# A change to a kernel

A Trainium2 kernel in raw Bass. Each change is traced through the code before it is run; then its result is given, and at the end why.

## The inputs

From the reference program:

~~~python
kernel_name = 'mk_macaron_d2_jaxref_r8_5c6e75'
~~~

The reference program's inputs, by name, type and shape:

~~~text
L0_attn_x: float32 [8, 512, 128]
L0_attn_A: float32 [32, 32]
L0_attn_Bm: float32 [32, 32]
L0_attn_C: float32 [128, 32]
L0_attn_D: float32 [128]
L0_attn_W_in: float32 [32, 128]
L0_attn_b_in: float32 [32]
L0_ffn_gate_w: float32 [8, 128]
L0_ffn_w1: float32 [8, 128, 512]
L0_ffn_b1: float32 [8, 512]
L0_ffn_w2: float32 [8, 512, 128]
L0_ffn_b2: float32 [8, 128]
L1_attn_w_qkv: float32 [128, 384]
L1_attn_w_out: float32 [128, 128]
L1_ffn_ln_gamma: float32 [128]
L1_ffn_ln_beta: float32 [128]
L1_ffn_mu: float32 [128, 16, 16]
L1_ffn_scale: float32 [1]
L1_ffn_w1: float32 [16, 128, 32]
L1_ffn_b1: float32 [16, 32]
L1_ffn_w2: float32 [16, 32, 128]
L1_ffn_b2: float32 [16, 128]
~~~

## The kernel

This version passes the check below. Parts that the changes do not touch are left out, as marked.

~~~python
from contextlib import ExitStack
import concourse.bass as bass
import numpy as np
from concourse import mybir
F32 = mybir.dt.float32
BF16 = mybir.dt.bfloat16
I32 = mybir.dt.int32
ALU = mybir.AluOpType
ACT = mybir.ActivationFunctionType
AX = mybir.AxisListType
P = 128
B, S, D = 8, 512, 128
T = B * S // P
TB = S // P
N = 32
NJ = P // N
LEVELS = 9
E, F = 8, 512
FC = F // P
ROWS = T + E - 1
ME, MS, MH = 16, 16, 32
SLOTS = ME * MS
MG = P // MH
H, DH = 16, 8
Q_PART, K_PART = (0, 0, 1, 0, 2, 1), (0, 1, 0, 2, 0, 1)
STACK = DH * len(Q_PART)
E_AT = (0, 512, 1024, 896)
E_LEN = 1280
BIG = 1e30
ONE_ONE = float(np.array([0x3F803F80], np.uint32).view(np.float32)[0])
AHEAD = 6
NOWHERE = 8192
EPS = 1e-5
C_ID, C_EM, C_TILE, C_TCOL, C_P1, C_TRI, C_IOTA, C_ONE = 0, 128, 384, 423, 455, 456, 584, 712
C_ALL = C_ONE + 256
R_COS, R_SIN, R_MQ, R_MK, R_ALL = 0, S, 2 * S, 2 * S + P, 2 * S + 2 * P
def shape_constants():
    c = np.zeros((P, C_ALL), np.float32)
    p = np.arange(P)
    c[:, C_ID:C_ID + P] = np.eye(P)
    c[:, C_EM:C_EM + E * T] = np.repeat(np.arange(E) - E, T)
    c[:, C_TILE:C_TILE + ROWS] = np.arange(ROWS)
    c[:, C_TCOL:C_TCOL + T] = np.arange(T)
    c[:, C_P1] = p + 1
    c[:, C_TRI:C_TRI + P] = p[:, None] < p[None, :]
    c[:, C_IOTA:C_IOTA + P] = p
    c[:, C_ONE:C_ONE + 256] = 1.0
    return c
def rotary_constants():
    c = np.zeros((P, R_ALL), np.float32)
    inv_freq = (1.0 / np.float32(10000.0) ** (np.arange(0, DH, 2, dtype=np.float32) / DH)).astype(np.float32)
    freqs = np.arange(S, dtype=np.float32)[None, :] * inv_freq[:, None]
    dim = (np.arange(P) // (H // 2)) % DH % (DH // 2)
    c[:, R_COS:R_COS + S] = np.cos(freqs)[dim]
    upper = (np.arange(P) // (H // 2)) % DH >= DH // 2
    c[:, R_SIN:R_SIN + S] = np.sin(freqs)[dim] * np.where(upper, 1, -1)[:, None]
    p = np.arange(P)
    c[:, R_MQ:R_MQ + P] = np.where(p[None, :] > p[:, None], -BIG, 0)
    c[:, R_MK:R_MK + P] = np.where(p[:, None] > p[None, :], -BIG, 0)
    return c
def later(i):
    return not isinstance(i, int) or i > 0
def peeled(engine, start, stop, body):
    body(start)
    with engine.Fori(start + 1, stop) as i:
        body(i)
class Chain:
    def __init__(self, engine, sem, n=0):
        self.engine, self.sem, self.n = engine, sem, n
    def mark(self, instruction):
        instruction.then_inc(self.sem, 1)
        self.n += 1
    def sync(self):
        self.engine.wait_ge(self.sem, self.n)
    def __call__(self, instruction):
        self.mark(instruction)
        self.sync()
def build(nc, a, consts, rotary, out, xhat_dram, yrow_dram, stages="fsf"):
    ctx = ExitStack()
    with ctx:
        def sb(name, shape, dt=F32):
            return ctx.enter_context(nc.sbuf_tensor(name, shape, dt))
        def sem(name):
            return ctx.enter_context(nc.semaphore(name))
        psum = ctx.enter_context(nc.psum_tensor("psum", [P, 8 * 512], F32))
# ... lines 86 to 102 left out
        def carve(area, at, shape, dt=F32):
            n = int(np.prod(shape)) * (2 if dt == BF16 else 4) // 4
            v = area[:, at:at + n]
            if dt != F32:
                v = v.bitcast(dt)
            names = "abcde"[:len(shape)]
            return v.rearrange(f"p ({' '.join(names)}) -> p {' '.join(names)}", **dict(zip(names[1:], shape[1:]))) if len(shape) > 1 else v
# ... lines 110 to 113 left out
        BN = E * D // P
# ... lines 115 to 161 left out
        beta = sb("beta", [P, D])
# ... lines 163 to 167 left out
        xn = carve(arena3, 0, (T, D))
# ... lines 169 to 198 left out
        cut = sb("cut", [P, 2, 3, S], BF16)
# ... lines 200 to 207 left out
        mixw_in, mix_set = sem("mixw_in"), [sem(f"mix_set{i}") for i in range(4)]
# ... lines 209 to 217 left out
        def mix_loads(sp):
# ... lines 219 to 222 left out
            if "m" in stages:
                sp.dma_start(mu[:], a["L1_ffn_mu"].rearrange("d e s -> d (e s)")).then_inc(mixw_in, 16)
                sp.dma_start(gamma[:], a["L1_ffn_ln_gamma"].partition_broadcast(P)).then_inc(mixw_in, 16)
                sp.dma_start(beta[:], a["L1_ffn_ln_beta"].partition_broadcast(P)).then_inc(mixw_in, 16)
                sp.dma_start(mscale[:], a["L1_ffn_scale"].partition_broadcast(P)).then_inc(mixw_in, 16)
                sp.dma_start(mw1[:], a["L1_ffn_w1"].rearrange("e d h -> d e h")).then_inc(mixw_in, 16)
                for q in range(MG):
                    sp.dma_start(mw2[MH * q:MH * q + MH], a["L1_ffn_w2"].rearrange("(g q) h d -> q h g d", q=MG)[q]).then_inc(mixw_in, 16)
                    sp.dma_start(mb1[MH * q:MH * q + MH], a["L1_ffn_b1"].rearrange("(g q) h -> q h g", q=MG)[q],
                                 allow_slow_non_contiguous=True).then_inc(mixw_in, 16)
                for e in range(ME):
                    h, r = e // 8, MS * (e % 8)
                    sp.dma_start(mb2[r:r + MS, h, :], a["L1_ffn_b2"][e].partition_broadcast(MS)).then_inc(mixw_in, 16)
        def load_sync(sp):
            xin = a["L0_attn_x"].rearrange("b (k p) d -> p (b k) d", p=P)
            for i in range(4):
                sp.dma_start(x[:, 8 * i:8 * i + 8, :], xin[:, 8 * i:8 * i + 8, :]).then_inc(x_in[i], 16)
            if "f" not in stages:
                mix_loads(sp)
                return
            sp.dma_start(bsplit[:, 0, :], a["L0_ffn_b2"].rearrange("e f -> (e f)").rearrange("(p i) -> p i", p=P)).then_inc(bias_in, 16)
            mix_loads(sp)
            sp.dma_start(w1[:], a["L0_ffn_w1"].rearrange("e d f -> d e f")).then_inc(w1_in, 16)
        def bias_rows(sp):
            sp.wait_ge(bias_cut, 1)
            sp.wait_ge(rows_zeroed, 1)
            for r in range(3):
                sp.dma_start(b2rows[r:r + 1, :], bparts[:, r, :]).then_inc(biasrow_in, 16)
# ... lines 251 to 268 left out
        def setup_gpsimd(pool):
            pool.memset(a_pow[:], 0.0).then_inc(zeroed, 1)
            pool.memset(win_z[:], 0.0)
            pool.memset(bm_diag[:], 0.0)
            pool.memset(c_diag[:], 0.0).then_inc(zeroed, 1)
            if "f" in stages:
                pool.memset(b2rows[:], 0.0).then_inc(rows_zeroed, 1)
# ... lines 276 to 307 left out
        def setup_tensor(pe):
            pe.wait_ge(cst_in, 16)
            pe.wait_ge(gate_in, 32)
            pe.transpose(bank[0][:, 0:E], gate_rows[:], ident[0:E, 0:E])
            pe.transpose(bank[0][:, E:E + E * FC], b1_quarters[:], ident[0:E * FC, 0:E * FC]).then_inc(turned_w, 1)
# ... lines 313 to 327 left out
        MIXW = 16 * (5 + 2 * MG + ME)
        def slots_unit_first(dve):
            dve.wait_ge(mixw_in, MIXW)
            nc.vector.tensor_tensor(mu_t[:, 0], mu[:], mu[:], ALU.mult).then_inc(mix_set[0], 1)
        def slots_unit_tensor(pe):
            pe.wait_ge(mix_set[0], 1)
            pe.matmul(bank[7][:, 0:SLOTS], cst[:, C_ONE:C_ONE + P], mu_t[:, 0], start=True, stop=True).then_inc(mix_set[1], 1)
            pe.wait_ge(mix_set[2], 1)
        def slots_unit_scalar(act):
            act.wait_ge(mix_set[1], 1)
            nc.scalar.activation(mu_t[:, 1], bank[7][:, 0:SLOTS], ACT.Sqrt).then_inc(mix_set[2], 1)
        def slots_unit_last(dve, chain):
            dve.wait_ge(mix_set[2], 1)
            chain(nc.vector.tensor_scalar(mu_t[:, 0], mu_t[:, 1], 1e-12, None, ALU.max))
            chain(nc.vector.reciprocal(mu_t[:, 1], mu_t[:, 0]))
            nc.vector.tensor_tensor(mu[:], mu[:], mu_t[:, 1], ALU.mult).then_inc(mix_set[3], 1)
        early = stages[0] == "f" and "m" in stages
        GT = 8
        GROUPS = T // GT
# ... lines 347 to 372 left out
        def stats_root(act, n, g):
            if n == len(stages) or ("root", n, g) in taken:
                return
            taken.add(("root", n, g))
            c = slice(GT * g, GT * g + GT)
            act.wait_ge(var_sem, GROUPS * n + g + 1)
            nc.scalar.activation(st[:, 8, c], st[:, 7, c], ACT.Sqrt).then_inc(root_sem, 1)
        def stats_finish(dve, n, g):
            if n == len(stages) or ("finish", n, g) in taken:
                return
            taken.add(("finish", n, g))
            c = slice(GT * g, GT * g + GT)
            dve.wait_ge(root_sem, GROUPS * n + g + 1)
            stats_chain(nc.vector.reciprocal(rstd[:, c], st[:, 8, c]))
            nc.vector.scalar_tensor_tensor(shift_by[:, c], mean[:, c], -1.0, rstd[:, c], ALU.mult, ALU.mult).then_inc(ready_sem, 1)
            if n in after_finish:
                after_finish[n](dve, g)
        def stats_after(dve, n, g):
            stats_take(dve, n, g)
            if g:
                stats_finish(dve, n, g - 1)
            if g == GROUPS - 1:
                stats_finish(dve, n, g)
        def normalise_scalar(act, n, s, at, copy_to, stored=None, stored_at=None):
            def tiles(g):
                act.wait_ge(ready_sem, GROUPS * n + g + 1)
                for r in range(GT):
                    if r % TB == 0 and g:
# ... lines 401 to 414 left out
        FFN_COUNTS = dict(v=0, normed=T, turned=T, xT_ready=B, gated=B, log_ready=1, exp_ready=1,
                          one_ready=1, ranked=1, hot_ready=T, tile_ready=1, inverted=1, rows_ready=1, expert_ready=1, g_turned=ROWS,
                          xgT=ROWS, h_mm=ROWS, h_out=ROWS, h_turned=ROWS, hT_ready=ROWS, y_mm=ROWS, y_ready=ROWS)
        RING_COUNTS = dict(stored=[16 * 4] * 2, gathered=[16 * len(range(i, ROWS, AHEAD)) for i in range(AHEAD)],
# ... lines 419 to 422 left out
        def ffn(n):
# ... lines 424 to 440 left out
            def vector(dve):
# ... lines 442 to 490 left out
                for t in range(T):
                    nc.vector.tensor_scalar(lane_hot[:, t, :], iota_bf[:], lane[:, t:t + 1], None, ALU.is_equal).then_inc(s["hot_ready"], 1)
                ends = r_e[0:1, 2, :].unsqueeze(1).to_broadcast([1, ROWS, E])
                tile_no = cst[0:1, C_TILE:C_TILE + ROWS].unsqueeze(2).to_broadcast([1, ROWS, E])
                chain(nc.vector.tensor_tensor(expert_cmp[:], ends, tile_no, ALU.is_le))
                chain(nc.vector.tensor_reduce(expert_f[:], expert_cmp[:], AX.X, ALU.add))
# ... lines 497 to 503 left out
                nc.vector.scalar_tensor_tensor(scatter_row[:], token, -1.0, pad, ALU.add, ALU.add).then_inc(s["rows_ready"], 1)
                if n == 0 and early:
                    slots_unit_last(dve, chain)
                chains["f"] = chain.n
                dve.wait_ge(s["expert_ready"], at["expert_ready"] + 1)
                def hidden(j, k):
                    e = dve.value_load(expert_of[0:1, bass.ds(j, 1)], min_val=0, max_val=E - 1)
                    dve.wait_ge(s["h_turned"], at["h_turned"] + j + 1)
                    for c in range(FC):
                        last = nc.vector.tensor_scalar(hidT[:, k % 2, c, :], bank[4 + k % 2][:, c * P:c * P + P],
                                                       b1T[:, bass.ds(e * FC + c, 1)], 0.0, ALU.add, ALU.max)
                    last.then_inc(s["hT_ready"], 1)
                def result(j, k, used):
                    dve.wait_ge(s["y_mm"], at["y_mm"] + j + 1)
                    if later(used):
                        dve.wait_ge(scattered[k % 3], at["scattered"][k % 3] + used)
                    nc.vector.tensor_copy(yg[:, k % 3, :], bank[6 + k % 2][:, 0:D]).then_inc(s["y_ready"], 1)
                def six(i):
                    for k in range(6):
                        hidden(6 * i + k + 1, k + 1)
                        result(6 * i + k, k, 16 * (2 * i + k // 3))
                hidden(0, 0)
                peeled(dve, 0, 6, six)
                for j in range(36, ROWS):
                    if j + 1 < ROWS:
                        hidden(j + 1, j + 1)
                    result(j, j, 16 * (j // 3))
                for g in range(GROUPS):
                    dve.wait_ge(back[g], at["back"][g] + 16)
                    for t in range(GT * g, GT * g + GT):
# ... lines 534 to 536 left out
            def scalar(act):
                normalise_scalar(act, n, s, at, xT, stored, at["stored"])
                act.wait_ge(s["one_ready"], at["one_ready"] + 1)
                nc.scalar.activation(r_log[:], r_exp[:], ACT.Exp).then_inc(s["exp_ready"], 1)
                if n == 0 and "s" in stages:
                    scan_setup_scalar(act)
                if n == 0 and early:
                    slots_unit_scalar(act)
                def tokens(j, k):
                    act.wait_ge(s["g_turned"], at["g_turned"] + j + 1)
                    nc.scalar.copy(xgT[:, k % 2, :], bank[k % 2][:, 0:P]).then_inc(s["xgT"], 1)
                def hidden(j, k):
                    act.wait_ge(s["h_mm"], at["h_mm"] + j + 1)
                    nc.scalar.copy(hid[:, k % 2, :], bank[2 + k % 2][:]).then_inc(s["h_out"], 1)
# ... lines 551 to 559 left out
            def tensor(pe):
                if n == stages.index("f"):
                    pe.wait_ge(placed_w, 1)
                with pe.Fori(0, 4) as i:
# ... lines 564 to 577 left out
                pe.matmul(bank[3][:, 256:512], ones_bf[:], one_hot, start=True, stop=True).then_inc(s["ranked"], 1)
                if n == 0 and "s" in stages:
                    scan_setup_tensor(pe)
                if n == 0 and early:
                    slots_unit_tensor(pe)
                pe.wait_ge(s["tile_ready"], at["tile_ready"] + 1)
# ... lines 584 to 592 left out
                def turn_in(j, k, have):
                    pe.wait_ge(gathered[k % AHEAD], at["gathered"][k % AHEAD] + have)
                    pe.transpose(bank[k % 2][:, 0:P], xg[:, k % AHEAD, :], ident).then_inc(s["g_turned"], 1)
                def expert(j):
                    return pe.value_load(expert_of[0:1, bass.ds(j, 1)], min_val=0, max_val=E - 1)
                def up(j, k, e):
                    pe.wait_ge(s["xgT"], at["xgT"] + j + 1)
                    pe.matmul(bank[2 + k % 2][:], xgT[:, k % 2, :], w1[:, bass.ds(e, 1), :], start=True, stop=True).then_inc(s["h_mm"], 1)
                def turn_hidden(j, k):
                    pe.wait_ge(s["h_out"], at["h_out"] + j + 1)
                    for c in range(FC):
                        last = pe.transpose(bank[4 + k % 2][:, c * P:c * P + P], hid[:, k % 2, c * P:c * P + P], ident)
                    last.then_inc(s["h_turned"], 1)
                def down(j, k, e):
                    pe.wait_ge(s["hT_ready"], at["hT_ready"] + j + 1)
                    if later(j):
                        pe.wait_ge(s["y_ready"], at["y_ready"] + j)
                    pe.matmul(bank[6 + k % 2][:, 0:D], ones3[:], b2rows[:, bass.ds(e * D, D)], start=True, stop=False)
                    for c in range(FC):
                        last = pe.matmul(bank[6 + k % 2][:, 0:D], hidT[:, k % 2, c, :], w2[:, bass.ds(e, 1), c, :],
                                         start=False, stop=(c == FC - 1))
                    last.then_inc(s["y_mm"], 1)
# ... lines 615 to 620 left out
                def six(i):
                    e = {}
                    for k in range(6):
                        turn_in(6 * i + k + 3, k + 3, 16 * (i + (k + 3) // AHEAD + 1))
                        e[k + 2] = expert(6 * i + k + 2)
                        up(6 * i + k + 2, k + 2, e[k + 2])
                        turn_hidden(6 * i + k + 1, k + 1)
                        down(6 * i + k, k, e[k] if k in e else expert(6 * i + k))
                peeled(pe, 0, 6, six)
                for j in range(ROWS, ROWS + 3):
# ... lines 631 to 639 left out
                def gather(j):
                    if j >= AHEAD:
                        pool.wait_ge(s["g_turned"], at["g_turned"] + j - AHEAD + 1)
                    pool.indirect_dma_start(xg[:, j % AHEAD, :], None, xhat_dram, bass.IndirectOffsetOnAxis(gather_row[:, j:j + 1], 0)).then_inc(gathered[j % AHEAD], 16)
# ... lines 644 to 652 left out
        def scan(n):
# ... lines 654 to 656 left out
            def vector(dve):
                chain = Chain(dve, s["v"])
                for g in range(2):
                    dve.wait_ge(s["ub_mm"], g + 1)
                    nc.vector.tensor_copy(half(state, g), bank[4 + g][:]).then_inc(s["level_done"], 1)
                for l in range(LEVELS):
                    for g in range(2):
                        dve.wait_ge(s["level_mm"], 2 * l + g + 1)
                        dve.wait_ge(s["level_done"], 2 * l + g + 1)
                        nc.vector.tensor_tensor(half(state, g), half(state, g), bank[6 + g][:], ALU.add).then_inc(s["level_done"], 1)
                for b in range(B):
                    dve.wait_ge(s["y_mm"], b + 1)
                    dve.wait_ge(s["d_added"], b + 1)
                    tiles = x[:, TB * b:TB * b + TB, :].rearrange("p t d -> p (t d)")
                    nc.vector.tensor_tensor(tiles, tiles, bank[4 + b % 4][:], ALU.add).then_inc(x_done[n + 1], TB)
                    if b % 2:
                        stats_after(dve, n + 1, b // 2)
            def half(v, g):
                return v[:, 4 * g:4 * g + 4, :].rearrange("p b c -> p (b c)")
            def gpsimd(pool):
                pool.wait_ge(scanw_in, 16 * (2 + 3 * NJ))
                with pool.Fori(0, B) as b:
                    pool.wait_ge(s["normed"], TB * b + TB)
                    tiles = x[:, bass.ds(TB * b, TB), :]
                    pool.tensor_tensor(tiles, tiles, d_rep[:].unsqueeze(1).to_broadcast([P, TB, D]), ALU.add).then_inc(s["d_added"], 1)
            def scalar(act):
                normalise_scalar(act, n, s, at, xT)
                act.wait_ge(scanw_in, 16 * (2 + 3 * NJ))
                for g in range(2):
                    act.wait_ge(s["u_mm"], 4 * g + 4)
                    nc.scalar.activation(half(u1, g), bank[2 + g][:], ACT.Identity, bias=b_in[:, 0:1]).then_inc(s["u_kept"], 1)
            def tensor(pe):
                for g in range(2):
                    with pe.Fori(0, 2) as i:
                        for h in range(2):
                            for k in range(TB):
                                pe.wait_ge(s["normed"], 16 * g + 8 * i + 4 * h + k + 1)
                                pe.transpose(bank[h][:, k * P:k * P + P], xh[:, 4 * h + k, :], ident).then_inc(s["turned"], 1)
                        for h in range(2):
                            pe.wait_ge(s["xT_ready"], 4 * g + 2 * i + h + 1)
                            for k in range(TB):
                                last = pe.matmul(bank[2 + g][:, bass.ds((2 * i + h) * P, P)], win_z[:, k, :],
                                                 xT[:, h, k * P:k * P + P], start=(k == 0), stop=(k == TB - 1))
                            last.then_inc(s["u_mm"], 1)
                for g in range(2):
                    pe.wait_ge(s["u_kept"], g + 1)
                    pe.matmul(bank[4 + g][:], bm_diag[:], half(u1, g), start=True, stop=True).then_inc(s["ub_mm"], 1)
                for l in range(LEVELS):
                    step = 1 << l
                    for g in range(2):
                        pe.wait_ge(s["level_done"], 2 * l + g + 1)
                        to = bank[6 + g][:].rearrange("p (b c) -> p b c", b=4)
                        h = state[:, 4 * g:4 * g + 4, :]
                        if step < P:
                            pe.matmul(to[:, :, step:], a_pow[:, l, 64:], h[:, :, 0:P - step], start=True, stop=True)
                            last = pe.matmul(to[:, :, 0:step], a_pow[:, l, 32:160], h[:, :, P - step:], start=True, stop=True)
                        else:
                            shift = N * step // P
                            last = pe.matmul(to, a_pow[:, l, 64 - shift:192 - shift], h, start=True, stop=True)
                        last.then_inc(s["level_mm"], 1)
                for b in range(B):
                    if b == 0:
                        pe.wait_ge(s["level_done"], 2 * LEVELS + 1)
                    if b == 3:
                        pe.wait_ge(s["level_done"], 2 * LEVELS + 2)
                    if b >= 4:
                        pe.wait_ge(x_done[n + 1], TB * (b - 3))
                    pe.matmul(bank[4 + b % 4][:], state[:, b, :], c_diag[:].rearrange("p j d -> p (j d)"), start=True, stop=True).then_inc(s["y_mm"], 1)
            return dict(sync=lambda sp: None, vector=vector, scalar=scalar, tensor=tensor, gpsimd=gpsimd)
        BY_ACT = 6
        MIX_COUNTS = dict(v=0, centered=GROUPS * BY_ACT, centered_v=GROUPS * (GT - BY_ACT), scaled=B, xn=B, squared=T, norm_sqrt=2, unit_ready=2, unit=B, turned=T,
                          xT_ready=B, logit_c=2 * B, logit_d=2 * B, max_c=2 * B, max_d=2 * B, exp_c=T, exp_d=2 * B,
                          turn_c0=B, turn_c1=B, turn_d0=B, turn_d1=B, kept_c0=B, kept_c1=B, kept_d0=B, kept_d1=B,
                          in_mm=B, in_kept=2 * B, in_turned=B, slotT=B, h_mm=MG, h_gelu=MG * MG, out_mm=4, out_kept=4,
                          y_mm=B, weights=B, cleared=1)
        mix_sems = {k: sem(f"m_{k}") for k in MIX_COUNTS}
        def mix(n):
            s, at = mix_sems, {k: v * stages[:n].count("m") for k, v in MIX_COUNTS.items()}
            def centre_vector(dve, g):
                dve.wait_ge(ready_sem, GROUPS * n + g + 1)
                for t in range(GT * g + BY_ACT, GT * g + GT):
                    nc.vector.tensor_scalar(xn[:, t, :], x[:, t, :], mean[:, t:t + 1], rstd[:, t:t + 1],
                                            ALU.subtract, ALU.mult).then_inc(s["centered_v"], 1)
            after_finish[n] = centre_vector
            def vector(dve):
                chain = Chain(dve, s["v"], chains["m"])
                if not early and n == stages.index("m"):
                    slots_unit_first(dve)
                    slots_unit_last(dve, chain)
                for b in range(B):
                    dve.wait_ge(s["scaled"], at["scaled"] + b + 1)
                    tiles = xn[:, TB * b:TB * b + TB, :]
                    nc.vector.tensor_tensor(tiles, tiles, beta[:].unsqueeze(1).to_broadcast([P, TB, D]), ALU.add).then_inc(s["xn"], 1)
                norm, unit = st[:, 3, :], st[:, 4, :]
                for half in range(2):
                    c = slice(T // 2 * half, T // 2 * half + T // 2)
                    dve.wait_ge(s["norm_sqrt"], at["norm_sqrt"] + half + 1)
                    chain(nc.vector.tensor_scalar(norm[:, c], st[:, 2, c], 1e-12, None, ALU.max))
                    chain(nc.vector.reciprocal(unit[:, c], norm[:, c]))
                    nc.vector.tensor_scalar(unit[:, c], unit[:, c], mscale[:, 0:1], None, ALU.mult).then_inc(s["unit_ready"], 1)
                def max_c(b):
                    for j in range(2):
                        dve.wait_ge(s["logit_c"], at["logit_c"] + 2 * b + j + 1)
                        nc.vector.tensor_reduce(neg_c[:, bass.ds(b, 1), 2 * j:2 * j + 2], bank[2 + j][:].rearrange("p (k s) -> p k s", k=2),
                                                AX.X, ALU.max, negate=True).then_inc(s["max_c"], 1)
                def max_d(b):
                    for j in range(2):
                        dve.wait_ge(s["logit_d"], at["logit_d"] + 2 * b + j + 1)
                        nc.vector.tensor_reduce(neg_d[:, bass.ds(b, 1), j:j + 1], bank[4 + j][:], AX.X, ALU.max, negate=True).then_inc(s["max_d"], 1)
                def keep_c(b):
                    dve.wait_ge(s["turn_c1"], at["turn_c1"] + b + 1)
                    nc.vector.tensor_copy(combT[:, 1, bass.ds(b, 1), :], bank[7][:]).then_inc(s["kept_c1"], 1)
                def keep_d(b, h):
                    dve.wait_ge(s["turn_d1"], at["turn_d1"] + b + 1)
                    nc.vector.tensor_copy(disp[:, h, 2:4, :].rearrange("p k s -> p (k s)"), bank[7][:]).then_inc(s["kept_d1"], 1)
                    nc.vector.reciprocal(inv_d[:, bass.ds(b, 1), :], sum_d[:, bass.ds(b, 1), :]).then_inc(s["weights"], 1)
                def keep_in(b):
                    dve.wait_ge(s["in_mm"], at["in_mm"] + b + 1)
                    dve.wait_ge(s["weights"], at["weights"] + b + 1)
                    for j in range(2):
                        nc.vector.tensor_scalar(slot_in[:, j, :], bank[1][:, j * D:j * D + D], inv_d[:, bass.ds(b, 1), j:j + 1], None,
                                                ALU.mult).then_inc(s["in_kept"], 1)
                def step(b, h):
                    keep_c(b)
                    max_c(b + 1)
                    keep_d(b, h)
                    max_d(b + 1)
                    keep_in(b)
                max_c(0)
                max_d(0)
                step(0, 0)
                with dve.Fori(0, 3) as i:
                    step(2 * i + 1, 1)
                    step(2 * i + 2, 0)
                keep_c(7)
                keep_d(7, 1)
                keep_in(7)
                chain(nc.vector.reciprocal(inv_c[:], sum_c[:]))
                chain(nc.vector.tensor_scalar(inv_c[:], inv_c[:], 0.5, None, ALU.mult))
                chains["m"] = chain.n
                for h in range(2):
                    for j in range(2):
                        dve.wait_ge(s["out_mm"], at["out_mm"] + 2 * h + j + 1)
                        nc.vector.tensor_tensor(slot_out[:, h, 4 * j:4 * j + 4, :], bank[2 + 2 * h + j][:].rearrange("p (b d) -> p b d", b=4),
                                                mb2[:, h, :].unsqueeze(1).to_broadcast([P, 4, D]), ALU.add).then_inc(s["out_kept"], 1)
                for b in range(B):
                    dve.wait_ge(s["y_mm"], at["y_mm"] + b + 1)
# ... lines 804 to 809 left out
            Y_BANK = (6, 0, 1, 4)
            def gpsimd(pool):
                pool.wait_ge(mixw_in, MIXW)
                for b in range(B):
                    if b % 2 == 0:
                        pool.wait_ge(s["centered"], at["centered"] + BY_ACT * (b // 2) + TB)
                    else:
                        pool.wait_ge(s["centered"], at["centered"] + BY_ACT * (b // 2 + 1))
                        pool.wait_ge(s["centered_v"], at["centered_v"] + (GT - BY_ACT) * (b // 2 + 1))
                    tiles = xn[:, TB * b:TB * b + TB, :]
                    pool.tensor_tensor(tiles, tiles, gamma[:].unsqueeze(1).to_broadcast([P, TB, D]), ALU.mult).then_inc(s["scaled"], 1)
                def units(b):
                    pool.wait_ge(s["unit_ready"], at["unit_ready"] + b // (B // 2) + 1)
                    h = b % 2
                    tiles = slice(TB * b, TB * b + TB)
                    if b >= 2:
                        pool.wait_ge(s["turned"], at["turned"] + TB * (b - 1))
                    pool.tensor_tensor(xh[:, TB * h:TB * h + TB, :], xn[:, tiles, :], st[:, 4, tiles].unsqueeze(2).to_broadcast([P, TB, D]),
                                       ALU.mult).then_inc(s["unit"], 1)
                for b in range(B):
                    units(b)
                pool.memset(hid_diag[:], 0.0).then_inc(s["cleared"], 1)
            def scalar(act):
                def centre(g):
                    act.wait_ge(ready_sem, GROUPS * n + g + 1)
                    for t in range(GT * g, GT * g + BY_ACT):
                        nc.scalar.activation(xn[:, t, :], x[:, t, :], ACT.Identity, bias=shift_by[:, t:t + 1],
                                             scale=rstd[:, t:t + 1]).then_inc(s["centered"], 1)
                def squares(half):
                    for t in range(T // 2 * half, T // 2 * half + T // 2):
                        if t % TB == 0:
                            act.wait_ge(s["xn"], at["xn"] + t // TB + 1)
                        if t >= GT:
                            act.wait_ge(s["squared"], at["squared"] + t - GT + 1)
                        nc.scalar.activation(square[:, t % GT, :], xn[:, t, :], ACT.Square, accum_out=st[:, 5, t:t + 1]).then_inc(s["squared"], 1)
                    act.wait_ge(s["squared"], at["squared"] + T // 2 * half + T // 2)
                    c = slice(T // 2 * half, T // 2 * half + T // 2)
                    nc.scalar.activation(st[:, 2, c], st[:, 5, c], ACT.Sqrt).then_inc(s["norm_sqrt"], 1)
                def copy_xT(b, h):
                    act.wait_ge(s["turned"], at["turned"] + TB * b + TB)
                    nc.scalar.copy(xT[:, h, :], bank[0][:]).then_inc(s["xT_ready"], 1)
                def exp_c(b, h):
                    for k in range(TB):
                        t = bass.ds(TB * b + k, 1)
                        act.wait_ge(s["max_c"], at["max_c"] + 2 * b + k // 2 + 1)
                        nc.scalar.activation(comb[:, h, k, :], bank[2 + k // 2][:, SLOTS * (k % 2):SLOTS * (k % 2) + SLOTS], ACT.Exp,
                                             bias=neg_c[:, bass.ds(b, 1), k:k + 1], accum_out=sum_c[:, t]).then_inc(s["exp_c"], 1)
                def exp_d(b, h):
                    for j in range(2):
                        act.wait_ge(s["max_d"], at["max_d"] + 2 * b + j + 1)
                        nc.scalar.activation(disp_s[:, h, j, :], bank[4 + j][:], ACT.Exp, bias=neg_d[:, bass.ds(b, 1), j:j + 1],
                                             accum_out=sum_d[:, bass.ds(b, 1), j:j + 1]).then_inc(s["exp_d"], 1)
                def keep_c(b):
                    act.wait_ge(s["turn_c0"], at["turn_c0"] + b + 1)
                    nc.scalar.copy(combT[:, 0, bass.ds(b, 1), :], bank[6][:]).then_inc(s["kept_c0"], 1)
                def keep_d(b, h):
                    act.wait_ge(s["turn_d0"], at["turn_d0"] + b + 1)
                    nc.scalar.copy(disp[:, h, 0:2, :].rearrange("p k s -> p (k s)"), bank[6][:]).then_inc(s["kept_d0"], 1)
                def keep_slots(b):
                    act.wait_ge(s["in_turned"], at["in_turned"] + b + 1)
                    nc.scalar.copy(slotT[:, :, bass.ds(b, 1), :], bank[1][:, SLOTS:].rearrange("p (e s) -> p e s", e=ME)).then_inc(s["slotT"], 1)
                def step(b, h):
                    copy_xT(b + 1, 1 - h)
                    if later(b):
                        keep_slots(b - 1)
                    keep_c(b)
                    exp_c(b + 1, 1 - h)
                    keep_d(b, h)
                    exp_d(b + 1, 1 - h)
                stats_root(act, n, 0)
                for g in range(1, GROUPS):
                    stats_root(act, n, g)
                    centre(g - 1)
                centre(GROUPS - 1)
                if not early and n == stages.index("m"):
                    slots_unit_scalar(act)
                squares(0)
                copy_xT(0, 0)
                squares(1)
                exp_c(0, 0)
                exp_d(0, 0)
                step(0, 0)
                with act.Fori(0, 3) as i:
                    step(2 * i + 1, 1)
                    step(2 * i + 2, 0)
                keep_slots(6)
                keep_c(7)
                keep_d(7, 1)
                keep_slots(7)
                act.wait_ge(s["cleared"], at["cleared"] + 1)
                for g in range(MG):
                    act.wait_ge(s["h_mm"], at["h_mm"] + g + 1)
                    for q in range(MG):
                        r = slice(MH * q, MH * q + MH)
                        nc.scalar.activation(hid_diag[r, g, :, q, :], bank[g % 2][r, 0:P].rearrange("p (b s) -> p b s", b=B), ACT.Gelu,
                                             bias=mb1[r, g:g + 1]).then_inc(s["h_gelu"], 1)
            def tensor(pe):
                if not early and n == stages.index("m"):
                    slots_unit_tensor(pe)
                if n == stages.index("m"):
                    pe.wait_ge(mix_set[3], 1)
                def turn_tokens(b, h):
                    if later(b):
                        pe.wait_ge(s["xT_ready"], at["xT_ready"] + b)
                    pe.wait_ge(s["unit"], at["unit"] + b + 1)
                    for k in range(TB):
                        pe.transpose(bank[0][:, k * P:k * P + P], xh[:, TB * h + k, :], ident).then_inc(s["turned"], 1)
                def logits_c(b, h):
                    pe.wait_ge(s["xT_ready"], at["xT_ready"] + b + 1)
                    if later(b):
                        pe.wait_ge(s["exp_c"], at["exp_c"] + TB * b)
                    for k in range(TB):
                        last = pe.matmul(bank[2 + k // 2][:, SLOTS * (k % 2):SLOTS * (k % 2) + SLOTS], xT[:, h, k * P:k * P + P], mu[:],
                                         start=True, stop=True)
                        if k % 2:
                            last.then_inc(s["logit_c"], 1)
                def logits_d(b, h):
                    if later(b):
                        pe.wait_ge(s["exp_d"], at["exp_d"] + 2 * b)
                    for j in range(2):
                        pe.matmul(bank[4 + j][:], mu[:, j * P:j * P + P], xT[:, h, :], start=True, stop=True).then_inc(s["logit_d"], 1)
                def turn_c(b, h):
                    pe.wait_ge(s["exp_c"], at["exp_c"] + TB * b + TB)
                    for j in range(2):
                        if later(b):
                            pe.wait_ge(s[f"kept_d{j}"], at[f"kept_d{j}"] + b)
                        for k in range(TB):
                            last = pe.transpose(bank[6 + j][:, k * P:k * P + P], comb[:, h, k, j * P:j * P + P], ident)
                        last.then_inc(s[f"turn_c{j}"], 1)
                def turn_d(b, h):
                    pe.wait_ge(s["exp_d"], at["exp_d"] + 2 * b + 2)
                    for m in range(2):
                        pe.wait_ge(s[f"kept_c{m}"], at[f"kept_c{m}"] + b + 1)
                        for k in range(2):
                            for j in range(2):
                                c = SLOTS * k + P * j
                                last = pe.transpose(bank[6 + m][:, c:c + P], disp_s[:, h, j, (2 * m + k) * P:(2 * m + k + 1) * P], ident)
                        last.then_inc(s[f"turn_d{m}"], 1)
                def slots_in(b, h):
                    for m in range(2):
                        pe.wait_ge(s[f"kept_d{m}"], at[f"kept_d{m}"] + b + 1)
                    for j in range(2):
                        for k in range(TB):
                            last = pe.matmul(bank[1][:, j * D:j * D + D], disp[:, h, k, j * P:j * P + P], xn[:, bass.ds(TB * b + k, 1), :],
                                             start=(k == 0), stop=(k == TB - 1))
                    last.then_inc(s["in_mm"], 1)
                def turn_slots(b):
                    pe.wait_ge(s["in_kept"], at["in_kept"] + 2 * b + 2)
                    if later(b):
                        pe.wait_ge(s["slotT"], at["slotT"] + b)
                    for j in range(2):
                        last = pe.transpose(bank[1][:, SLOTS + j * P:SLOTS + j * P + P], slot_in[:, j, :], ident)
                    last.then_inc(s["in_turned"], 1)
                def step(b, h):
                    turn_tokens(b + 1, 1 - h)
                    if later(b):
                        turn_slots(b - 1)
                    turn_c(b, h)
                    logits_c(b + 1, 1 - h)
                    turn_d(b, h)
                    logits_d(b + 1, 1 - h)
                    slots_in(b, h)
# ... lines 972 to 985 left out
                pe.wait_ge(s["slotT"], at["slotT"] + B)
                pe.wait_ge(mixw_in, MIXW)
                for g in range(MG):
                    if g >= 2:
# ... lines 990 to 1013 left out
        def attention(n):
# ... lines 1015 to 1021 left out
            HALF = H // 2
            STEPS = ((0, "xt"), (1, "p0"), (2, "p1"), (3, "m1"), (7, "n0"), (8, "n1"), (9, "m0"),
                     (10, "n2"), (11, "n3"), (12, "to"), (13, "wo"), (15, "v"))
            RANGE = {"x": (-1, B - 2), "p": (-1, B - 2), "m1": (1, B), "m0": (0, B - 1), "n": (2, B + 1), "t": (2, B + 1),
                     "w": (2, B + 1), "v": (0, B - 1)}
            def active(i, step):
                if not isinstance(i, int):
                    return True
                lo, hi = RANGE[step if step in RANGE else step[0]]
                return lo <= i <= hi
            before = {}
# ... lines 1033 to 1036 left out
            def uses_before(i):
                return before[i] if isinstance(i, int) else before[2] + len(STEPS) * (i - 2)
            def odd_jobs(i, hh):
                base = uses_before(i)
                for k, (slot, step) in enumerate(st for st in STEPS if active(i, st[1])):
                    if slot == hh:
                        yield step, base + k
            def maxing(i):
                return not isinstance(i, int) or 0 <= i < B
            def exping(i):
                return not isinstance(i, int) or 1 <= i <= B
            SUM_BLOCKS = {1: (0,), 2: (1,), 3: (2, 3)}
            def groups(i, hh):
                if hh % 4:
                    g = hh // 4 - 1
                    b = i - 1
                    if g < 0:
                        g, b = 3, i - 2
                    if not isinstance(i, int) or 0 <= b < B:
                        yield b, g, 4 * b + g
            MAX_UNITS = ((0, (1,)), (1, (3,)), (2, (2, 0)))
            UNITS = {}
# ... lines 1059 to 1062 left out
            N_UNITS = H + H // 2
            def turns(engine, body):
                for i in (-1, 0, 1):
                    body(i, i % 2)
                with engine.Fori(1, 3) as r:
                    for par in range(2):
                        body(2 * r + par, par)
                for i in range(6, B + 2):
                    body(i, i % 2)
            def tensor(pe):
                pe.wait_ge(att_w, 1)
                def step_(i, par, step, m):
                    nxt = 1 - par
                    to = bank[7]
                    if m is not None and not (isinstance(m, int) and m == 0):
                        pe.wait_ge(s["misc_read"], m)
                    if step == "xt":
# ... lines 1080 to 1087 left out
                    elif step[0] == "m":
                        half = int(step[1])
                        pe.wait_ge(s["m_cut"], 2 * i + 1 if half == 0 else 2 * i)
                        for k in range(TB):
                            last = pe.transpose(to[0:3 * HALF, :].bitcast(BF16)[:, k * P:k * P + P],
# ... lines 1093 to 1105 left out
                def maxima(i, par, hh, unit, blocks):
                    half = hh // HALF
                    if hh % HALF == 0 and unit == 0:
                        pe.wait_ge(stack_in[half], 16 * 2 * len(Q_PART) * (i + 1))
                    number = 3 * (H * i + hh) + unit
                    to = bank[number % 2 if isinstance(i, int) else (3 * hh + unit) % 2]
                    if not (isinstance(i, int) and number < 2):
                        pe.wait_ge(s["max_read"], number - 1)
                    for col, k in zip((0, 3 * P), blocks):
# ... lines 1115 to 1119 left out
                def exponents(i, par, hh, which):
# ... lines 1121 to 1124 left out
                    for kind, h, u in UNITS[hh][which:which + 1]:
                        number = N_UNITS * (i - 1) + u
                        b0 = 2 + 2 * (u % 2)
                        if not (isinstance(i, int) and number < 2):
                            pe.wait_ge(s["prob"], number - 1)
                        for head, k, to in (((h, 0, bank[b0][:]), (h, 1, bank[b0 + 1][:, 0:3 * P]), (h, 3, bank[b0 + 1][:, 3 * P:])) if kind == "a"
# ... lines 1131 to 1134 left out
                def sums(b, g, number, vpar, blocks):
                    if blocks[0] == 0:
                        pe.wait_ge(s["prob"], N_UNITS * b + 6 * g + 6)
                        pe.wait_ge(s["values"], b + 1)
                        if later(number):
                            pe.wait_ge(s["sums_read"], number)
                    for k in blocks:
                        for j in range(4):
                            last = pe.matmul(bank[6][32 * j:32 * j + 32, k * P:], v_aug[vpar][:, k, 4 * g + j, :],
                                             prob_e[g % 2][:, j, E_AT[k]:E_AT[k] + S - k * P], start=(k == 0), stop=(k == TB - 1))
                    if blocks[-1] == TB - 1:
                        last.then_inc(s["sums_mm"], 1)
# ... lines 1147 to 1160 left out
            def vector(dve):
# ... lines 1162 to 1172 left out
                def body(i, par):
                    for hh in range(H):
                        if hh == 6 and active(i, "xt"):
                            dve.wait_ge(swap_in, 16 * 4 * (i + 2))
                            nc.vector.tensor_tensor(swapped[:], swapped[:], sin.unsqueeze(1).to_broadcast([P, 2, S]), ALU.mult).then_inc(s["sines"], 1)
                        if maxing(i):
                            for unit, blocks in MAX_UNITS:
# ... lines 1180 to 1199 left out
                        for step, m in odd_jobs(i, hh):
# ... lines 1201 to 1209 left out
                            elif step[0] == "n":
# ... lines 1211 to 1216 left out
                                nc.vector.tensor_tensor(o_tok[:, k, :].rearrange("p (h c) -> p h c", c=DH), got[:, :, 0:DH],
                                                        o_den[:].unsqueeze(2).to_broadcast([P, H, DH]), ALU.mult).then_inc(s["misc_read"], 1)
                            elif step == "wo":
                                dve.wait_ge(s["misc_mm"], m + 1)
                                tiles = x[:, bass.ds(TB * (i - 2), TB), :]
                                nc.vector.tensor_tensor(tiles, tiles, bank[7][:].rearrange("p (k d) -> p k d", k=TB), ALU.add).then_inc(x_done[n + 1], TB)
                                dve.wait_ge(x_done[n + 1], TB * (i - 1))
                                dve.sem_inc(s["misc_read"], 1)
                den_count = [0]
                den_base = {}
                def den_at(i):
                    if isinstance(i, int):
                        return den_count[0]
                    return den_count[0] + 24 * (i // 2 - 1) if False else den_loop(i)
                def den_loop(i):
                    return loop_den[0] + den_count[0] - loop_den[1]
                def rows_count(i, half):
                    return 2 * i if half else 2 * i + 1
# ... lines 1235 to 1254 left out
            def scalar(act):
                def normalise(b, h):
                    for k in range(TB):
                        t = bass.ds(TB * b + k, 1)
                        nc.scalar.activation(xh[:, TB * h + k, :], x[:, t, :], ACT.Identity, bias=shift_by[:, t],
                                             scale=rstd[:, t]).then_inc(s["normed"], 1)
                stats_root(act, n, 0)
                stats_root(act, n, 1)
                act.wait_ge(ready_sem, GROUPS * n + 1)
                normalise(0, 0)
                for g in range(2, GROUPS):
                    stats_root(act, n, g)
                def body(i, par):
# ... lines 1268 to 1271 left out
                    for hh in range(H):
                        if hh == 12 and (not isinstance(i, int) or i + 2 < B):
                            act.wait_ge(s["misc_mm"], uses_before(i) + 1)
                            if isinstance(i, int) and i < 0:
                                act.wait_ge(ready_sem, GROUPS * n + GROUPS)
                            normalise(i + 2, par)
                        if exping(i):
# ... lines 1279 to 1318 left out
            def gpsimd(pool):
                if n and stages[n - 1] == "m":
                    pool.wait_ge(mix_sems["h_mm"], MG * stages[:n].count("m"))
                elif n:
                    pool.wait_ge(x_done[n], T)
# ... lines 1324 to 1364 left out
                def maximum(b, par, half):
                    sp.wait_ge(s["m_rows"], 2 * b + 1 + half)
                    sp.dma_start(q_stack[par][STACK:STACK + 3, HALF * half:HALF * half + HALF, :], m_rows[:, half, :]).then_inc(m_in[half], 16)
                def swap(i):
                    off = [k for k, st in enumerate(x for x in STEPS if active(i, x[1])) if st[1] == "p1"][0]
                    sp.wait_ge(s["misc_read"], uses_before(i) + off + 1)
                    for r in range(4):
                        to = 32 * (r ^ 1)
                        sp.dma_start(swapped[to:to + 32], raw[32 * r:32 * r + 32]).then_inc(swap_in, 16)
                def stack(b, par, half):
                    if half == 0:
                        sp.wait_ge(s["parts"], b + 1)
                    if not (isinstance(b, int) and b < 2):
                        sp.wait_ge(s["exp_mm"], N_UNITS * (b - 2) + N_UNITS // 2 * (half + 1))
                    for r in range(len(Q_PART)):
                        for m, to, part in ((0, q_stack, Q_PART), (1, k_stack, K_PART)):
                            sp.dma_start(to[par][DH * r:DH * r + DH, HALF * half:HALF * half + HALF, :],
                                         cut[64 * half:64 * half + 64, m, part[r], :]).then_inc(stack_in[half], 16)
                def body(i, par):
                    if not isinstance(i, int) or 1 <= i <= B:
                        maximum(i - 1, 1 - par, 1)
                    if active(i, "xt"):
                        swap(i)
                    if maxing(i):
                        maximum(i, par, 0)
                    if active(i, "xt"):
                        for half in range(2):
                            stack(i + 1, 1 - par, half)
# ... lines 1393 to 1398 left out
        def _(sp):
            load_sync(sp)
            for part in parts:
                part["sync"](sp)
            to = out.rearrange("b (k p) d -> p (b k) d", p=P)
            for g in range(GROUPS):
                sp.wait_ge(x_done[len(stages)], GT * g + GT)
                sp.dma_start(to[:, GT * g:GT * g + GT, :], x[:, GT * g:GT * g + GT, :]).then_inc(stored_out, 16)
            sp.wait_ge(stored_out, 16 * GROUPS)
        @block.scalar
        def _(act):
            load_scalar(act)
            for part in parts:
                part["scalar"](act)
        @block.vector
        def _(dve):
            for g in range(GROUPS):
                stats_after(dve, 0, g)
            setup_vector(dve, Chain(dve, sem("setup_v")))
            if early:
                slots_unit_first(dve)
            for part in parts:
                part["vector"](dve)
        @block.gpsimd
        def _(pool):
            setup_gpsimd(pool)
            for part in parts:
                part["gpsimd"](pool)
        @block.tensor
        def _(pe):
            setup_tensor(pe)
            for part in parts:
                part["tensor"](pe)
STAGES = "fsfmam"
def kernel(**inputs):
# ... lines 1434 to 1439 left out
    ap = {k: nc.dram_tensor(k, v.shape, F32, kind="ExternalInput").ap() for k, v in arrays.items()}
    out = nc.dram_tensor("out", (B, S, D), F32, kind="ExternalOutput").ap()
    xhat_dram = nc.dram_tensor("xhat_rows", (B * S, D), F32).ap()
    yrow_dram = nc.dram_tensor("result_rows", (B * S, D), F32).ap()
# ... lines 1444 to 1446 left out
~~~

## The check

Each version is built for the chip and then run in the instruction-level simulator with its race detector on. The run must end, and the outputs must be finite and agree with the reference within bounds. A version can fail by a data race, a semaphore race, a deadlock, NaN or inf, wrong values, a read of memory that it has not written, or a refusal by the build. The simulator fills memory that was never written with NaN and refuses most reads of bytes that still belong to an earlier tile.

## Change 1, to the kernel above

~~~diff
--- before.py
+++ after.py
@@ -732,21 +732,28 @@
         mix_sems = {k: sem(f"m_{k}") for k in MIX_COUNTS}
         def mix(n):
             s, at = mix_sems, {k: v * stages[:n].count("m") for k, v in MIX_COUNTS.items()}
+            after_attention = n > 0 and stages[n - 1] == "a"
             def centre_vector(dve, g):
                 dve.wait_ge(ready_sem, GROUPS * n + g + 1)
                 for t in range(GT * g + BY_ACT, GT * g + GT):
                     nc.vector.tensor_scalar(xn[:, t, :], x[:, t, :], mean[:, t:t + 1], rstd[:, t:t + 1],
                                             ALU.subtract, ALU.mult).then_inc(s["centered_v"], 1)
+                if g and not after_attention:
+                    add_beta(dve, g - 1)
+            def add_beta(dve, g):
+                dve.wait_ge(mixw_in, MIXW)
+                for b in (2 * g, 2 * g + 1):
+                    dve.wait_ge(s["scaled"], at["scaled"] + b + 1)
+                    tiles = xn[:, TB * b:TB * b + TB, :]
+                    nc.vector.tensor_tensor(tiles, tiles, beta[:].unsqueeze(1).to_broadcast([P, TB, D]), ALU.add).then_inc(s["xn"], 1)
             after_finish[n] = centre_vector
             def vector(dve):
                 chain = Chain(dve, s["v"], chains["m"])
                 if not early and n == stages.index("m"):
                     slots_unit_first(dve)
                     slots_unit_last(dve, chain)
-                for b in range(B):
-                    dve.wait_ge(s["scaled"], at["scaled"] + b + 1)
-                    tiles = xn[:, TB * b:TB * b + TB, :]
-                    nc.vector.tensor_tensor(tiles, tiles, beta[:].unsqueeze(1).to_broadcast([P, TB, D]), ALU.add).then_inc(s["xn"], 1)
+                for g in range(GROUPS) if after_attention else (GROUPS - 1,):
+                    add_beta(dve, g)
                 norm, unit = st[:, 3, :], st[:, 4, :]
                 for half in range(2):
                     c = slice(T // 2 * half, T // 2 * half + T // 2)
@@ -880,10 +887,10 @@
                 for g in range(1, GROUPS):
                     stats_root(act, n, g)
                     centre(g - 1)
+                squares(0)
                 centre(GROUPS - 1)
                 if not early and n == stages.index("m"):
                     slots_unit_scalar(act)
-                squares(0)
                 copy_xT(0, 0)
                 squares(1)
                 exp_c(0, 0)
~~~

### Trace

1. The hunks in order.
- `after_attention`: a build-time flag. STAGES is "fsfmam", so it is False at n=3 and True at n=5.
- `centre_vector`: at n=3, g>=1 also runs `add_beta(dve, g - 1)`. It touches xn, beta, `scaled` and `xn`.
- `add_beta`: a new function with an added `mixw_in` wait. The old eight-trip loop in `vector` becomes group 3 at n=3, and groups 0..3 at n=5.
- `scalar`: `squares(0)` moves ahead of `centre(GROUPS - 1)`. It touches xn, square, st rows 5 and 2, `xn`, `squared` and `norm_sqrt`.

2. Is every beta addition made exactly once? At n=3, finishing g=1, 2, 3 gives groups 0, 1, 2, and `vector` gives group 3, so b = 0..7 in order. At n=5 the loop gives 0..7. `xn` rises by 8 per mix, matching `xn=B`. The `taken` test keeps `stats_finish` from running a hook twice. Closed.

3. Does DVE deadlock in the first early addition at n=3? `stats_after(2)` calls `stats_finish(1)`, whose `centre_vector(1)` then waits scaled >= 1 and 2.
- Pool b=0 needs centered >= 4; b=1 needs centered >= 6 and centered_v >= 2.
- ACT order is root(0), root(1), centre(0). root(1) needs only group 1's variance, taken earlier. centre(0) needs the ready count of group 0, given earlier.
- centered_v reached 2 in `centre_vector(0)`.
Nothing here needs group 3's statistics, which DVE takes afterwards. Closed.

4. The middle trip: `stats_finish(2)` inside `stats_after(3)`, after `stats_take(3)`, runs `add_beta(1)`, waiting scaled 3 and 4. Pool needs centered 10, then 12, and centered_v 4. centre(1) follows root(2) and centre(0), and waits for group 1's ready count, already given. Closed.

5. The last trips: `stats_finish(3)` needs root(3). ACT issues it after centre(1), and its variance is already taken. `add_beta(2)` needs centered 16 and 18, centered_v 6; centre(2) supplies 18 before `squares(0)`. `squares(0)` needs xn = 4, supplied in step 4. Then centre(3) raises centered to 24 and DVE's `add_beta(3)` proceeds. The wait for `norm_sqrt` comes after that. No cycle.

6. Does Pool arrive in mix while DVE is still in ffn(2)? Part of Pool's ffn body is left out. DVE's final loop needs `back[g]`; at the first early addition x groups 0..2 have been added, so even a reload throttled on those additions would be free. The printed lines show no Pool wait on a later DVE event.

7. At n=5 the hook adds nothing, so attention's DVE code is unchanged. ACT passes centre(2), then `squares(0)` waits xn >= 8+4. DVE leaves the hooks after finishing group 3, whose root precedes `squares(0)`, then adds b=0..3. These need 12 more centered, provided by centre(0) and centre(1). It reaches b=6 only with centre(3), issued after `squares(0)`. DVE waits there after giving the xn that ACT wants. Closed.

8. Does the earlier `squares(0)` overwrite anything live? It writes st rows 5 and 2 in columns 0..15. centre(3), `centre_vector(3)` and `stats_finish(3)` use columns 24..31, so even a row alias is disjoint. `mean` and `rstd` columns 0..15 were consumed before xn reached 4, through centered, centered_v and scaled. The carving of square is left out; xn = 4 at n=3 comes only after DVE issued the group 3 ffn addition and its statistics, so the ffn result rows had been consumed; root(3), earlier on ACT, waits for group 3's variance.

9. Is xn ordered between engines? Batch b: ACT and DVE centre it, Pool waits both counts and scales, DVE waits `scaled` and adds, ACT waits `xn` and squares. Early additions touch group g-1 while centring writes other groups. For Pool `units`, `unit_ready` half 0 follows norm_sqrt 1, which follows the squared reads of b=0..3; half 1 does likewise. The VectorE page of the Trainium skill warns that the drain does not protect a same-engine read after write; each chain here crosses semaphores.

10. Is beta loaded? `mixw_in` reaches 16*(5+8+16)=464=MIXW, the full total, and `add_beta` waits for it. The DMA page requires the full count, and this is it. SP issues these loads at the start, so the wait cannot close a cycle.

11. Legality: the add is the same in-place SBUF form with the broadcast beta. `add_beta` is bound before any hook is called. No buffer or semaphore is added, and arithmetic per element is unchanged.

12. The riskiest new access is DVE's in-place addition during ffn(2)'s tail, closed by `dve.wait_ge(s["scaled"], at["scaled"] + b + 1)`; the riskiest wait is ACT's on xn = 4 ahead of centre(3), met by groups 0 and 1 alone. No fault was found, so the forecast is that it passes, with left-out aliases as the remaining doubt.

Verdict before the run: it passes the check (chance of passing: 88 in 100).

### Result

The version passed the check.

## Why change 1 passed

A near version deadlocked:

~~~text
DeadlockException: Deadlock detected!
simulate(): machine quiescent with 28 timeline(s) still parked — deadlock:
  core 0 I-14361: parked on SemWait { wait: SyncWait { sync_type: semaphore, id: 228, ant_name: Some("a4_misc_read"), wait_mode: sem_ge_imm, wait_value: Some(91), wait_reg: None }, receive_overhead_ns: 12 }
  core 0 I-2030: parked on SemWait { wait: SyncWait { sync_type: semaphore, id: 227, ant_name: Some("a4_misc_mm"), wait_mode: sem_ge_imm, wait_value: Some(95), wait_reg: None }, receive_overhead_ns: 8 }
[cut]
~~~

From that version to this one:

~~~diff
--- before.py
+++ after.py
@@ -733,4 +733,5 @@
         def mix(n):
             s, at = mix_sems, {k: v * stages[:n].count("m") for k, v in MIX_COUNTS.items()}
+            after_attention = n > 0 and stages[n - 1] == "a"
             def centre_vector(dve, g):
                 dve.wait_ge(ready_sem, GROUPS * n + g + 1)
@@ -738,5 +739,5 @@
                     nc.vector.tensor_scalar(xn[:, t, :], x[:, t, :], mean[:, t:t + 1], rstd[:, t:t + 1],
                                             ALU.subtract, ALU.mult).then_inc(s["centered_v"], 1)
-                if g:
+                if g and not after_attention:
                     add_beta(dve, g - 1)
             def add_beta(dve, g):
@@ -752,5 +753,6 @@
                     slots_unit_first(dve)
                     slots_unit_last(dve, chain)
-                add_beta(dve, GROUPS - 1)
+                for g in range(GROUPS) if after_attention else (GROUPS - 1,):
+                    add_beta(dve, g)
                 norm, unit = st[:, 3, :], st[:, 4, :]
                 for half in range(2):
~~~

The fragile place is mix at n=5, whose statistics hook runs inside DVE's attention stream. The call lines are left out, but `after_finish[n](dve, g)` runs at each finish.

The near version had only `if g:`, so the hook reached `add_beta` there and waited on `scaled`. Pool raises `scaled` only after `centered`, and ACT raises that in mix's `centre`, after its whole attention program. ACT's remaining attention work needs PE results, and PE needs `misc_read`, which DVE raises in later `odd_jobs`. The cycle closes.

The message fits. One use per active step gives 96 uses in attention, and the last turn holds numbers 90 to 95. A wait for `a4_misc_read` 91 is likely PE before the second of these. A wait for `a4_misc_mm` 95 is likely the reader of use 94, `to`. DVE's own wait is in the cut part.

`if g and not after_attention:` removes that wait, and `for g in range(GROUPS) if after_attention else (GROUPS - 1,):` makes all eight additions after attention.

At n=3 the hook runs in ffn's tail, after DVE's last `result`, so DVE owes the ffn's PE and ACT streams no further result, and ACT can reach `centre`. The rule comes from the code: an in-order stream must not wait for work that another stream queues behind something it still owes.

On a chip. No chip run of this version is shown, and a pass in the simulator leaves that open.

The trace in hindsight. Step 7 decided it: "At n=5 the hook adds nothing, so attention's DVE code is unchanged." It did not say which cycle that prevents, and step 12 placed the riskiest access in ffn(2)'s tail instead. Steps 3 to 5 took ACT as already in mix at n=3 without asking whether it could leave the ffn; the printed DVE order, all `result` calls before the `back` loop, supports it.

One sentence of step 9 is false for even batches: "Batch b: ACT and DVE centre it, Pool waits both counts and scales". ACT alone centres an even batch's four tiles, since BY_ACT is 6, and Pool waits only for `centered` there; the ordering still holds, and steps 3 to 5 use the right counts. Recounted: MIXW 464; centered 10, 12, 16, 18; centered_v 4 and 6; the n=5 offset 8.

Step 6 rested on left-out Pool lines, and step 8 on the unseen place of `square`. The pass settles both doubts for the simulator only.

To carry over. When a wait is moved into a hook that an earlier stage's instruction stream calls, check for each stage that can precede it whether the engines behind the wait must first finish work that needs this same stream.
